# A change to a kernel

A Trainium2 kernel in Tile for eight cores. Each change is traced through the code before it is run; then its result is given, and at the end why.

## The inputs

From the reference program:

~~~python
kernel_name = 'mk_xattn_ffn_d1_seqx_r8_1ece05'
~~~

The reference program's inputs, by name, type and shape, before any split over the cores:

~~~text
x: bfloat16 [16, 256, 128]
ctx_768: bfloat16 [16, 64, 96]
L0_xattn_Wq: bfloat16 [128, 128]
L0_xattn_bq: bfloat16 [128]
L0_xattn_Wk: bfloat16 [96, 128]
L0_xattn_bk: bfloat16 [128]
L0_xattn_Wv: bfloat16 [96, 128]
L0_xattn_bv: bfloat16 [128]
L0_xattn_Wo: bfloat16 [128, 128]
L0_xattn_bo: bfloat16 [128]
L0_ffn_gate_w: bfloat16 [64, 128]
L0_ffn_gate_bias: bfloat16 [64]
L0_ffn_eg_w: bfloat16 [64, 64, 128]
L0_ffn_eu_w: bfloat16 [64, 64, 128]
L0_ffn_ed_w: bfloat16 [64, 128, 64]
L0_ffn_sg_w: bfloat16 [128, 128]
L0_ffn_su_w: bfloat16 [128, 128]
L0_ffn_sd_w: bfloat16 [128, 128]
~~~

## The kernel

This version passes the check below.

~~~python
import contextlib
import ml_dtypes
import numpy as np
import concourse.bass as bass
from concourse import mybir
from concourse.libnrt import PhysicalAddress, get_dma_mask_from_physical, logical_to_physical_core_id
BF = mybir.dt.bfloat16
F32 = mybir.dt.float32
I32 = mybir.dt.int32
ACT = mybir.ActivationFunctionType
ALU = mybir.AluOpType
AX = mybir.AxisListType
ENG = mybir.EngineType
RG = [list(range(8))]
SHARD = ("core_a", "core_b", "hbm")
SCALE = 1.0 / float(np.sqrt(8.0))
NFIX = 8
NLATE = 32 - NFIX
POOL = (0, 1, 2, 3, 4)
CACT = (5, 6, 7)
NEX = 6
LIMIT = 60.0
SAFE = "the value is a sum of one-hot products with a table of valid offsets"
def input_shard_spec():
    return {
        "x": (SHARD, None, None),
        "ctx_768": (SHARD, None, None),
        "L0_ffn_eg_w": (SHARD, None, None),
        "L0_ffn_eu_w": (SHARD, None, None),
        "L0_ffn_ed_w": (SHARD, None, None),
    }
C_SEL, C_ONE, C_M4, C_IO, C_TL, C_TU, C_EC, C_H, C_END = 0, 256, 320, 324, 388, 452, 516, 518, 534
def _consts():
    c = np.zeros((128, C_END), np.float32)
    for r in range(4):
        for hh in range(4):
            pp, s2 = divmod(hh, 2)
            o = C_SEL + pp * 128 + s2 * 64
            c[32 * r + hh, o : o + 64] = -1.0
    for p in range(128):
        s2 = p // 64
        for pp in range(2):
            o = C_ONE + pp * 32 + pp * 16 + s2 * 8
            c[p, o : o + 8] = 1.0
        c[p, C_M4 + (p % 32) // 8] = 1.0
        c[p, C_H + p // 8] = 1.0
    c[:, C_IO : C_IO + 64] = np.arange(64)[None]
    e = np.arange(64)
    c[:64, C_TL : C_TL + 64] = e[None, :] < e[:, None]
    c[:64, C_TU : C_TU + 64] = e[:, None] < e[None, :]
    c[:64, C_EC] = 128 * e
    c[:, C_EC + 1] = 1.0
    return c.astype(ml_dtypes.bfloat16)
def bc(ap, dim, n):
    shape = list(ap.shape)
    shape[dim] = n
    return ap.broadcast_to(shape)
def kernel(tc, ins, outs):
    nc = tc.nc
    out = outs[0]
    const_d = nc.inline_tensor(_consts(), name="kconst")
    ident_d = nc.inline_tensor(np.eye(128).astype(ml_dtypes.bfloat16), name="kident")
    x, ctx = ins["x"], ins["ctx_768"]
    with tc.sbuf_pool(name="sb", bufs=1) as sb:
        nc.scalar.preload_act_table_set("natural_log_exp_and_others")
        xs = sb.tile([128, 2, 2, 128], BF, name="xs")
        gu_raw = sb.tile([128, 8, 128], BF, name="gu_raw")
        d_raw = sb.tile([128, 8, 64], BF, name="d_raw")
        ctx_s = sb.tile([128, 96], BF, name="ctx_s")
        cst = sb.tile([128, C_END], BF, name="cst")
        idt = sb.tile([128, 128], BF, name="idt")
        bqf = sb.tile([128, 1], F32, name="bqf")
        wq = sb.tile([128, 128], BF, name="wq")
        wk = sb.tile([96, 128], BF, name="wk")
        wv = sb.tile([96, 128], BF, name="wv")
        wo = sb.tile([128, 128], BF, name="wo")
        bqk = sb.tile([128, 2], BF, name="bqk")
        rows = sb.tile([1, 2, 128], BF, name="rows")
        sh_raw = sb.tile([128, 3, 128], BF, name="sh_raw")
        gw_raw = sb.tile([64, 128], BF, name="gw_raw")
        gb = sb.tile([128, 64], BF, name="gb")
        gbc = sb.tile([64, 1], BF, name="gbc")
        sp = nc.sync.dma_start
        sp(out=xs[:].rearrange("p b j h -> p b (j h)"), in_=x.rearrange("b (p j) h -> p b (j h)", j=2))
        sp(out=idt[:], in_=ident_d[:, :])
        sp(out=ctx_s[:], in_=ctx.rearrange("b s c -> (b s) c"))
        sp(out=wk[:], in_=ins["L0_xattn_Wk"][:, :])
        sp(out=wq[:], in_=ins["L0_xattn_Wq"][:, :])
        sp(out=gu_raw[0:64], in_=ins["L0_ffn_eg_w"].rearrange("e i h -> i e h"))
        sp(out=gu_raw[64:128], in_=ins["L0_ffn_eu_w"].rearrange("e i h -> i e h"))
        sp(out=wv[:], in_=ins["L0_xattn_Wv"][:, :])
        sp(out=d_raw[:], in_=ins["L0_ffn_ed_w"].rearrange("e h i -> h e i"))
        sp(out=wo[:], in_=ins["L0_xattn_Wo"][:, :])
        sp(out=rows[:, 1], in_=ins["L0_xattn_bo"].rearrange("(o p) -> o p", o=1))
        sp(out=gw_raw[:], in_=ins["L0_ffn_gate_w"][:, :])
        for i, n in enumerate(("sg", "su", "sd")):
            sp(out=sh_raw[:, i], in_=ins[f"L0_ffn_{n}_w"][:, :])
        po = nc.gpsimd.dma_start
        po(out=cst[:], in_=const_d[:, :])
        po(out=bqk[:, 1:2], in_=ins["L0_xattn_bk"].rearrange("(p o) -> p o", o=1))
        po(out=bqk[:, 0:1], in_=ins["L0_xattn_bq"].rearrange("(p o) -> p o", o=1))
        po(out=rows[:, 0], in_=ins["L0_xattn_bv"].rearrange("(o p) -> o p", o=1))
        po(out=gb[:], in_=bc(ins["L0_ffn_gate_bias"].rearrange("(o e) -> o e", o=1), 0, 128))
        po(out=gbc[:], in_=ins["L0_ffn_gate_bias"].rearrange("(p o) -> p o", o=1))
        ident = idt[:]
        eps = sb.tile([128, 1], F32, name="eps")
        nc.vector.memset(eps[:], 1e-5)
        zer = sb.tile([128, 512], BF, name="zer")
        nc.vector.memset(zer[:], 0.0)
        ones1 = sb.tile([1, 128], BF, name="ones1")
        nc.vector.memset(ones1[:], 1.0)
        vbd = sb.tile([128, 2, 8, 32], BF, name="vbd")
        nc.vector.memset(vbd[:], 0.0)
        combT = sb.tile([128, 512], BF, name="combT")
        nc.vector.memset(combT[64:128], 0.0)
        ex = sb.tile([128, NFIX, 2, 64], BF, name="ex")
        nc.vector.memset(ex[64:128], 0.0)
        exl = sb.tile([128, NEX, 2, 64], BF, name="exl")
        nc.vector.memset(exl[64:128], 0.0)
        prm2 = sb.tile([128, 48], BF, name="prm2")
        nc.vector.memset(prm2[64:128], 0.0)
        biasp = sb.tile([128, 64], F32, name="biasp")
        my_gu = sb.tile([128, 1024], BF, name="my_gu")
        my_d = sb.tile([128, 1024], BF, name="my_d")
        all_gu = sb.tile([128, 8, 1024], BF, name="all_gu")
        all_d = sb.tile([128, 8, 1024], BF, name="all_d")
        w_gu = sb.tile([128, NFIX, 2, 2, 64], BF, name="w_gu")
        w_gul = sb.tile([128, NLATE, 2, 2, 64], BF, name="w_gul")
        w_d = [sb.tile([128, 128], BF, name=f"w_d{j}") for j in range(NFIX)]
        w_dl = sb.tile([128, NLATE, 128], BF, name="w_dl")
        shT = sb.tile([128, 448], BF, name="shT")
        x2h = sb.tile([128, 512], BF, name="x2h")
        res = sb.tile([128, 512], BF, name="res")
        got = [sb.tile([128, 512], BF, name=f"got{r}") for r in range(1, 8)]
        cnt_i = sb.tile([1, 2], I32, name="cnt_i")
        late_i = sb.tile([1, 48], I32, name="late_i")
        rank = sb.tile([64, 1], F32, name="rank")
        agu = all_gu[:].rearrange("p r f -> p (r f)")
        ad = all_d[:].rearrange("p r f -> p (r f)")
        def gather_gu(w, off, j, s2):
            return nc.gpsimd.tensor_copy(w[:, j, :, s2], agu[:, bass.ds(off, 128)].rearrange("p (g i) -> p g i", g=2))
        def gather_d(w, off, j, s2):
            ps = slice(64 * s2, 64 * s2 + 64)
            return nc.gpsimd.tensor_copy((w[j][ps] if isinstance(w, list) else w[ps, j]), ad[ps, bass.ds(off, 128)])
        def fetch_d(w, off, j, s2):
            ps = slice(64 * s2, 64 * s2 + 64)
            return nc.sync.dma_start(out=(w[j][ps] if isinstance(w, list) else w[ps, j]), in_=ad[ps, bass.ds(off, 128)])
        with tc.psum_pool(name="px", bufs=1) as px, tc.sbuf_pool(name="sm", bufs=1) as sm, tc.manual_schedule(engines={ENG.PE, ENG.Activation, ENG.DVE, ENG.SP, ENG.Pool}):
            def ring(shape, dt, name):
                return px.tile(shape, dt, name=name, tag="s", bufs=4)
            def one(tag, shape, dt, name):
                return px.tile(shape, dt, name=name, tag=tag, bufs=1)
            V, A, T = nc.vector, nc.scalar, nc.tensor
            x2 = px.tile([128, 4, 128], F32, name="x2")
            x2f = x2[:].rearrange("p t h -> p (t h)")
            def half(b):
                return slice(256 * b, 256 * b + 256)
            def ln_tiles(n, name):
                return [sb.tile([128, n] + sfx, F32, name=k + name) for k, sfx in (("st", [6]), ("mv", [2]), ("rs", []))]
            def rstd(rs, mv):
                A.activation(rs[:], mv[:, :, 1], ACT.Ln, bias=eps[:])
                A.activation(rs[:], rs[:], ACT.Exp, scale=-0.5)
            def warm(tag, n, cols=512):
                junk = ring([128, 512], F32, "junk") if tag == "s" else one(tag, [128, 512], F32, "junk")
                for _ in range(n):
                    T.matmul(junk[:, 0:cols], zer[:, 0:128], zer[:, 0:cols], start=True, stop=True)
            xn = sb.tile([128, 4, 128], BF, name="xn")
            xT = sb.tile([128, 512], BF, name="xT")
            qT = sb.tile([128, 512], BF, name="qT")
            kT = sb.tile([128, 2, 64], BF, name="kT")
            cT = sb.tile([96, 2, 2, 64], BF, name="cT")
            kbd = sb.tile([128, 2, 4, 64], BF, name="kbd")
            ln1 = [ln_tiles(2, f"a{b}") for b in range(2)]
            xT_ps = [None, None]
            q_ps = [None, None]
            def stats(b):
                st, mv, _ = ln1[b]
                for j in range(2):
                    V.bn_stats(st[:, j], xs[:, b, j])
                for j in range(2):
                    V.bn_aggr(mv[:, j], st[:, j])
            def norm(b, j):
                _, mv, rs = ln1[b]
                V.tensor_scalar(xn[:, 2 * b + j], xs[:, b, j], mv[:, j, 0:1], rs[:, j : j + 1], ALU.subtract, ALU.mult)
            def x_T(b):
                xT_ps[b] = ring([128, 256], BF, "xT_ps")
                for j in range(2):
                    T.transpose(xT_ps[b][:, 128 * j : 128 * j + 128], xn[:, 2 * b + j], ident)
            def q_mm(b):
                q_ps[b] = ring([128, 256], F32, "q_ps")
                T.matmul(q_ps[b][:], wq[:], xT[:, half(b)], start=True, stop=True)
            def k_bd(b):
                (G if b else V).tensor_tensor(kbd[:, b], bc(kT[:, b].unsqueeze(1), 1, 4), bc(cst[:, C_M4 : C_M4 + 4].unsqueeze(2), 2, 64), ALU.mult)
            G = nc.gpsimd
            gbf = sb.tile([64, 1], F32, name="gbf")
            r_gt = sb.tile([64, 64], F32, name="r_gt")
            r_eq = sb.tile([64, 64], F32, name="r_eq")
            prm = sb.tile([64, 64], BF, name="prm")
            ix_i = sb.tile([1, 64], I32, name="ix_i")
            rk = sb.tile([64, 1], F32, name="rk")
            stack = contextlib.ExitStack()
            G.tensor_copy(bqf[:], bqk[:, 0:1])
            cc = stack.enter_context(tc.collective(replica_groups=RG, shared_outs=[all_gu[:], all_d[:]], sems=2))
            qk_m = sb.tile([128, 3], F32, name="qk_m")
            qk_b = sb.tile([128, 1], BF, name="qk_b")
            bnd = sb.tile([1, 1], F32, name="bnd")
            bnd_i = sb.tile([1, 1], I32, name="bnd_i")
            def amax(i, ap):
                V.tensor_reduce(qk_m[:, i : i + 1], ap, AX.X, ALU.max, apply_absolute_value=True)
            warm("moe", 6)
            stats(0)
            cT_ps = one("r", [96, 128], BF, "cT_ps")
            T.transpose(cT_ps[:], ctx_s[:], ident)
            rstd(*ln1[0][:0:-1])
            A.copy(cT[:], bc(cT_ps[:].rearrange("c (b s) -> c b s", b=2).unsqueeze(2), 2, 2))
            stats(1)
            rstd(*ln1[1][:0:-1])
            T.matmul(x2f, ident, xs[:].rearrange("p b j h -> p (b j h)"), start=True, stop=True, skip_group_check=True)
            k_ps = one("c", [128, 2, 64], F32, "k_ps")
            T.matmul(k_ps[:], wk[:], cT[:, :, 0], start=True, stop=True)
            A.activation(kT[:], k_ps[:], ACT.Identity, bias=bqk[:, 1:2])
            norm(0, 0)
            norm(0, 1)
            x_T(0)
            warm("moe", 1)
            norm(1, 0)
            V.tensor_copy(xT[:, half(0)], xT_ps[0][:])
            norm(1, 1)
            q_mm(0)
            x_T(1)
            A.activation(qT[:, half(0)], q_ps[0][:], ACT.Identity, bias=bqk[:, 0:1])
            k_bd(0)
            k_bd(1)
            G.tensor_copy(gbf[:], gbc[:])
            G.tensor_scalar(r_gt[:], gb[0:64], gbf[:], None, ALU.is_gt)
            G.tensor_scalar(r_eq[:], gb[0:64], gbf[:], None, ALU.is_equal)
            amax(2, kT[:].rearrange("p b s -> p (b s)"))
            V.tensor_copy(xT[:, half(1)], xT_ps[1][:])
            tp = one("moe", [128, 8, 128], BF, "tp")
            for e in range(8):
                T.transpose(tp[:, e], gu_raw[:, e], ident)
            q_mm(1)
            amax(0, qT[:, half(0)])
            V.tensor_scalar(qT[:, half(1)], q_ps[1][:], bqf[:], None, ALU.add)
            V.tensor_copy(my_gu[:], tp[:].rearrange("p e f -> p (e f)"))
            amax(1, qT[:, half(1)])
            V.scalar_tensor_tensor(qk_b[:], qk_m[:, 0:1], qk_m[:, 1:2], qk_m[:, 2:3], ALU.max, ALU.mult)
            pT = sb.tile([128, 2, 4, 2, 256], BF, name="pT")
            def scores_T(b, r, m=None):
                rr = slice(32 * r, 32 * r + 32)
                e_ps = ring([128, 2, 256], F32, "e_ps")
                for pp in range(2):
                    T.matmul(e_ps[:, pp], kbd[rr, b, 2 * pp : 2 * pp + 2].rearrange("p h k -> p (h k)"), qT[rr, half(b)], start=True, stop=m is None, tile_position=(32 * r, 0))
                    if m is not None:
                        T.matmul(e_ps[:, pp], cst[rr, C_SEL + 128 * pp : C_SEL + 128 * pp + 128], m[rr, half(b)], start=False, stop=True, tile_position=(32 * r, 0))
                A.activation(pT[:, b, r], e_ps[:], ACT.Exp, scale=SCALE)
            for r in range(3):
                scores_T(0, r)
            warm("r", 2)
            scores_T(0, 3)
            scores_T(1, 0)
            v_ps = one("c", [128, 2, 128], F32, "v_ps")
            for b in range(2):
                T.matmul(v_ps[:, b], cT[:, b].rearrange("c u s -> c (u s)"), wv[:], start=True, stop=False)
                T.matmul(v_ps[:, b], ones1[:], rows[:, 0], start=False, stop=True)
            cc.remote_dma_broadcast_einops(all_gu[:], my_gu[:], remote_sem=cc.sems[0], repeat="R p f -> S p R f")
            G.tensor_tensor(r_eq[:], r_eq[:], cst[0:64, C_TL : C_TL + 64], ALU.mult)
            G.tensor_tensor(r_eq[:], r_eq[:], r_gt[:], ALU.add)
            G.tensor_scalar(biasp[:], gb[:], 0.5, None, ALU.add)
            scores_T(1, 1)
            bd_ps = one("r", [1, 16], F32, "bd_ps")
            T.matmul(bd_ps[:, 0:16], qk_b[:], cst[:, C_H : C_H + 16], start=True, stop=True)
            def v_bd(b):
                vv = v_ps[:, b].rearrange("k (r q d) -> k r q d", r=4, q=4)
                vb = vbd[:, b].rearrange("k p c -> k (p c)").rearrange("k (r z) -> k r z", r=4)
                for s2 in range(2):
                    ps = slice(64 * s2, 64 * s2 + 64)
                    for pp in range(2):
                        o = pp * 48 + s2 * 8
                        V.tensor_copy(vb[ps, :, o : o + 8], vv[ps, :, 2 * pp + s2])
            scores_T(1, 2)
            scores_T(1, 3)
            tp2 = one("moe", [128, 8, 128], BF, "tp2")
            for e in range(8):
                for s2 in range(2):
                    T.transpose(tp2[64 * s2 : 64 * s2 + 64, e], d_raw[:, e], ident)
            v_bd(0)
            V.tensor_reduce(bnd[:], bd_ps[:, 0:16], AX.X, ALU.max)
            V.tensor_scalar(bnd_i[:], bnd[:], LIMIT / SCALE, None, ALU.is_gt)
            v_bd(1)
            sT_ps = one("r", [128, 448], BF, "sT_ps")
            for i in range(3):
                T.transpose(sT_ps[:, 128 * i : 128 * i + 128], sh_raw[:, i], ident)
            T.transpose(sT_ps[:, 384:448], gw_raw[:], idt[0:64, 0:64])
            _, (big,) = nc.values_load_multi_w_load_instructions(bnd_i[0:1, 0:1], min_val=0, max_val=1, skip_runtime_bounds_check_because=SAFE)
            with tc.If(big > 0):
                m_sb = sb.tile([128, 4, 4, 32], BF, name="m_sb")
                mT = sb.tile([128, 512], BF, name="mT")
                V.memset(m_sb[:], 0.0)
                for b in range(2):
                    for r in range(4):
                        rr = slice(32 * r, 32 * r + 32)
                        s_ps = ring([128, 2, 256], F32, "s_ps")
                        for j in range(2):
                            t = 2 * b + j
                            T.matmul(s_ps[:, j], qT[rr, 128 * t : 128 * t + 128], kbd[rr, b].rearrange("p h k -> p (h k)"), start=True, stop=True, tile_position=(32 * r, 0))
                        V.tensor_reduce(m_sb[:, 2 * b : 2 * b + 2, r, 0:4], s_ps[:].rearrange("p j (h k) -> p j h k", h=4), AX.X, ALU.max)
                    mT_ps = ring([128, 256], BF, "mT_ps")
                    for j in range(2):
                        T.transpose(mT_ps[:, 128 * j : 128 * j + 128], m_sb[:, 2 * b + j].rearrange("p r c -> p (r c)"), ident)
                    A.copy(mT[:, half(b)], mT_ps[:])
                    for r in range(4):
                        scores_T(b, r, mT)
            at = sb.tile([128, 512], BF, name="at")
            rd = sb.tile([128, 512], F32, name="rd")
            xn2 = sb.tile([128, 4, 128], BF, name="xn2")
            ln2 = [ln_tiles(2, f"b{b}") for b in range(2)]
            hold = {}
            def attend_mm(b):
                den_ps = ring([128, 256], F32, "den_ps")
                for pp in range(2):
                    for r in range(4):
                        T.matmul(den_ps[32 * r : 32 * r + 32], cst[:, C_ONE + 32 * pp : C_ONE + 32 * pp + 32], pT[:, b, r, pp], start=(pp == 0), stop=(pp == 1), tile_position=(0, 32 * r))
                return den_ps
            def attend_v(b):
                od_ps = one("c" if b == 0 else "moe", [128, 256], F32, "od_ps")
                for pp in range(2):
                    for r in range(4):
                        T.matmul(od_ps[32 * r : 32 * r + 32], vbd[:, b, 2 * r + pp], pT[:, b, r, pp], start=(pp == 0), stop=(pp == 1), tile_position=(0, 32 * r))
                return od_ps
            def attend_ln(b, den_ps):
                A.activation(rd[:, half(b)], den_ps[:], ACT.Ln)
            def attend_rd(b):
                A.activation(rd[:, half(b)], rd[:, half(b)], ACT.Exp, scale=-1.0)
            def attend(b, od_ps):
                V.tensor_tensor(at[:, half(b)], od_ps[:], rd[:, half(b)], ALU.mult)
            def x2_add(b):
                for t in (2 * b, 2 * b + 1):
                    T.matmul(x2[:, t], at[:, 128 * t : 128 * t + 128], wo[:], start=False, stop=True, skip_group_check=True)
            def ln2_stats(b):
                st, mv, rs = ln2[b]
                for j in range(2):
                    V.bn_stats(st[:, j], x2[:, 2 * b + j])
                for j in range(2):
                    V.bn_aggr(mv[:, j], st[:, j])
                rstd(rs, mv)
            def xn2_op(b, j):
                _, mv, rs = ln2[b]
                V.tensor_scalar(xn2[:, 2 * b + j], x2[:, 2 * b + j], mv[:, j, 0:1], rs[:, j : j + 1], ALU.subtract, ALU.mult)
            with stack:
                V.tensor_reduce(rank[:], r_eq[:], AX.X, ALU.add)
                V.tensor_scalar(prm[:], cst[0:64, C_IO : C_IO + 64], rank[:], None, ALU.is_equal)
                V.tensor_copy(my_d[:], tp2[:].rearrange("p e f -> p (e f)"))
                V.tensor_scalar(rk[:], rank[:], float(2 * NFIX), None, ALU.is_ge)
                A.copy(shT[:], sT_ps[:])
                den = [attend_mm(b) for b in range(2)]
                od = [attend_v(0)]
                od.append(attend_v(1))
                ix_ps = one("r", [1, 64], F32, "ix_ps")
                T.matmul(ix_ps[:], cst[0:64, C_EC : C_EC + 1], prm[:], start=True, stop=True)
                for b in range(2):
                    attend_ln(b, den[b])
                for b in range(2):
                    attend_rd(b)
                attend(0, od[0])
                for t in range(4):
                    T.matmul(x2[:, t], ones1[:], rows[:, 1], start=False, stop=True, skip_group_check=True)
                warm("s", 1)
                x2_add(0)
                attend(1, od[1])
                V.tensor_copy(ix_i[:], ix_ps[:])
                x2_add(1)
                ln2_stats(0)
                ln2_stats(1)
                xn2_op(0, 0)
                xn2_op(0, 1)
                xn2_op(1, 0)
                A.preload_act_table_set("silu_and_others")
                warm("c", 4)
                cc.remote_dma_broadcast_einops(all_d[:], my_d[:], remote_sem=cc.sems[1], repeat="R p f -> S p R f")
                nc.gpsimd.tensor_copy(ex[0:64], bc(prm[:, 0 : 2 * NFIX].rearrange("p (j s) -> p j s", s=2).unsqueeze(3), 3, 64))
                cc.wait_inc(cc.sems[0], 16, acquire=[all_gu[:]])
                cc.wait_inc(cc.sems[1], 16, acquire=[all_d[:]])
            th = sb.tile([128, 4, 64], F32, name="th")
            sc = sb.tile([128, 4, 64], F32, name="sc")
            gm = sb.tile([128, 4, 8], F32, name="gm")
            g8 = sb.tile([128, 4, 8], F32, name="g8")
            gk = sb.tile([128, 4, 8], F32, name="gk")
            ms = sb.tile([128, 4, 64], F32, name="ms")
            t8 = sb.tile([128, 4, 8], F32, name="t8")
            ssum = sb.tile([128, 4], F32, name="ssum")
            rsum = sb.tile([128, 4], F32, name="rsum")
            sel = sb.tile([128, 4, 64], F32, name="sel")
            comb = sb.tile([128, 4, 64], BF, name="comb")
            x2T = [None, None]
            def bt(b):
                return slice(2 * b, 2 * b + 2)
            def to_h(b):
                x2T[b] = ring([128, 256], BF, "x2T_ps")
                for j in range(2):
                    T.transpose(x2T[b][:, 128 * j : 128 * j + 128], xn2[:, 2 * b + j], ident)
            def logits(b):
                V.tensor_copy(x2h[:, half(b)], x2T[b][:])
                lg = one("c" if b == 0 else "moe", [128, 2, 64], F32, "lg")
                for j in range(2):
                    t = 2 * b + j
                    T.matmul(lg[:, j], x2h[:, 128 * t : 128 * t + 128], shT[:, 384:448], start=True, stop=True)
                A.activation(th[:, bt(b)], lg[:], ACT.Tanh, scale=0.5)
            def r_sc(b):
                V.scalar_tensor_tensor(sc[:, bt(b)], th[:, bt(b)], 0.5, bc(biasp[:].unsqueeze(1), 1, 2), ALU.mult, ALU.add)
            def r_gm(b):
                V.tensor_reduce(gm[:, bt(b)], sc[:, bt(b)].rearrange("p t (g e) -> p t g e", g=8), AX.X, ALU.max)
            def r_g8(b):
                for t in (2 * b, 2 * b + 1):
                    V.max(g8[:, t], gm[:, t])
            def r_gk(b):
                V.tensor_tensor(gk[:, bt(b)], gm[:, bt(b)], bc(g8[:, bt(b), 3:4], 2, 8), ALU.is_ge)
            def r_ms(b):
                V.tensor_tensor(ms[:, bt(b)].rearrange("p t (g e) -> p (t g) e", g=8), sc[:, bt(b)].rearrange("p t (g e) -> p (t g) e", g=8), bc(gk[:, bt(b)].rearrange("p t g -> p (t g)").unsqueeze(2), 2, 8), ALU.mult)
            def r_t8(b):
                for t in (2 * b, 2 * b + 1):
                    V.max(t8[:, t], ms[:, t])
            def r_sum(b):
                V.tensor_reduce(ssum[:, bt(b)], t8[:, bt(b), 0:6], AX.X, ALU.add)
            def r_sel(b):
                for t in (2 * b, 2 * b + 1):
                    V.scalar_tensor_tensor(sel[:, t], ms[:, t], t8[:, t, 5:6], ms[:, t], ALU.is_ge, ALU.mult)
            def r_eps(b):
                V.tensor_scalar(ssum[:, bt(b)], ssum[:, bt(b)], 1e-8, None, ALU.add)
            def r_rec(b):
                V.reciprocal(rsum[:, bt(b)], ssum[:, bt(b)])
            def r_comb(b):
                for t in (2 * b, 2 * b + 1):
                    V.tensor_scalar(comb[:, t], sel[:, t], rsum[:, t : t + 1], None, ALU.mult)
            def r_combT(b):
                cbT_ps = one("moe" if b else "r", [64, 256], BF, "cbT_ps")
                for j in range(2):
                    T.transpose(cbT_ps[:, 128 * j : 128 * j + 128], comb[:, 2 * b + j], ident)
                V.tensor_copy(combT[0:64, half(b)], cbT_ps[:])
            s_sb = [sm.tile([128, 512], BF, name=f"s_sb{i}") for i in range(NFIX + 2)]
            u_sb = [sm.tile([128, 512], BF, name=f"u_sb{i}") for i in range(NFIX + 1)]
            su_sb = [sm.tile([128, 512], BF, name=f"su_sb{i}") for i in range(NFIX)]
            c_sb = [sm.tile([128, 512], BF, name=f"c_sb{i}") for i in range(3)]
            cu_sb = [sm.tile([128, 512], BF, name=f"cu_sb{i}") for i in range(4)]
            h_sb = [sm.tile([128, 512], BF, name=f"h_sb{i}") for i in range(5)]
            h_sh = sm.tile([128, 512], BF, name="h_sh")
            g_t, u_t, c_t = {}, {}, {}
            def wgu(w, j, g):
                return w[:, j, g].rearrange("p s i -> p (s i)")
            def s_of(j):
                return s_sb[NFIX if j < 0 else j][:]
            def gu_mm(j, t, g):
                t[j] = ring([128, 512], F32, "gu_ps")
                T.matmul(t[j][:], shT[:, 128 * g : 128 * g + 128] if j < 0 else wgu(w_gu, j, g), x2h[:], start=True, stop=True)
            def g_mm(j):
                gu_mm(j, g_t, 0)
            def u_mm(j):
                gu_mm(j, u_t, 1)
            def silu(j):
                A.activation(s_of(j), g_t[j][:], ACT.Silu)
            def pre(j):
                g_mm(j)
                u_mm(j)
                evac(j)
            def evac(j):
                silu(j)
                A.copy(u_sb[j if j >= 0 else NFIX][:], u_t[j][:])
                if j in POOL:
                    nc.gpsimd.tensor_tensor(su_sb[j][:], u_sb[j][:], s_of(j), ALU.mult)
            def cmb(j):
                c_t[j] = ring([128, 512], F32, "c_ps") if j in CACT else one(("c", "moe", "c", "moe", "r")[j], [128, 512], F32, "c_ps")
                T.matmul(c_t[j][:], ex[:, j].rearrange("p s f -> p (s f)"), combT[:], start=True, stop=True)
                if j in CACT:
                    A.copy(c_sb[(j + 1) % 3][:], c_t[j][:])
            def hid(j):
                V.tensor_tensor(h_sb[j % 5][:], (c_sb[(j + 1) % 3] if j in CACT else c_t[j])[:], su_sb[j][:], ALU.mult)
            def gate(j):
                V.tensor_tensor(su_sb[j][:], u_sb[j][:], s_of(j), ALU.mult)
            def down(j):
                for t in range(4):
                    h = (h_sh if j < 0 else h_sb[j % 5])[:, 128 * t : 128 * t + 128]
                    T.matmul(x2[:, t], h, shT[:, 256:384] if j < 0 else w_d[j][:], start=False, stop=True, skip_group_check=True)
            _, offs_po = nc.values_load_multi_w_load_instructions(ix_i[0:1, 0 : 2 * NFIX], engines=[ENG.Pool], min_val=0, max_val=63 * 128, skip_runtime_bounds_check_because=SAFE)
            for s in range(2 * NFIX):
                gather_gu(w_gu, offs_po[s], s // 2, s % 2)
            _, offs_sp = nc.values_load_multi_w_load_instructions(ix_i[0:1, 0 : 2 * NFIX], engines=[ENG.SP], min_val=0, max_val=63 * 128, skip_runtime_bounds_check_because=SAFE)
            for j in range(NFIX):
                fetch_d(w_d, offs_sp[2 * j], j, 0)
            for j in range(6, NFIX):
                fetch_d(w_d, offs_sp[2 * j + 1], j, 1)
            to_h(0)
            xn2_op(1, 1)
            to_h(1)
            logits(0)
            logits(1)
            r_sc(0)
            r_gm(0)
            pre(-1)
            r_g8(0)
            r_sc(1)
            r_gk(0)
            r_gm(1)
            r_ms(0)
            r_g8(1)
            pre(0)
            r_t8(0)
            r_gk(1)
            r_sum(0)
            r_ms(1)
            r_sel(0)
            r_eps(0)
            r_t8(1)
            r_rec(0)
            pre(1)
            for j in range(3):
                gather_d(w_d, offs_po[2 * j + 1], j, 1)
            pre(2)
            r_sum(1)
            r_comb(0)
            r_sel(1)
            r_eps(1)
            r_rec(1)
            pre(3)
            r_combT(0)
            r_comb(1)
            pre(4)
            for j in range(3, 6):
                gather_d(w_d, offs_po[2 * j + 1], j, 1)
            r_combT(1)
            lt = one("r", [64, 64], F32, "lt")
            act_f = sb.tile([64, 1], F32, name="act_f")
            act_b = sb.tile([64, 1], BF, name="act_b")
            pos = sb.tile([64, 1], F32, name="pos")
            for t in range(4):
                T.matmul(lt[:, 0:1], comb[:, t], cst[:, C_EC + 1 : C_EC + 2], start=(t == 0), stop=(t == 3))
            g_mm(5)
            cmb(0)
            cmb(1)
            u_mm(5)
            evac(5)
            V.scalar_tensor_tensor(act_f[:], lt[:, 0:1], 0.0, rk[:], ALU.is_gt, ALU.mult)
            V.tensor_copy(act_b[:], act_f[:])
            V.tensor_tensor(h_sh[:], u_sb[NFIX][:], s_of(-1), ALU.mult)
            lp = one("r", [64, 64], F32, "lp")
            T.matmul(lp[:, 0:1], cst[0:64, C_TU : C_TU + 64], act_b[:], start=True, stop=True)
            hid(0)
            pre(6)
            cmb(2)
            hid(1)
            V.tensor_copy(pos[:], lp[:, 0:1])
            V.tensor_scalar(prm2[0:64], cst[0:64, C_IO : C_IO + 48], pos[:], act_f[:], ALU.is_equal, ALU.mult)
            pre(7)
            cmb(3)
            hid(2)
            li = one("r", [1, 64], F32, "li")
            T.matmul(li[:, 0:48], cst[0:64, C_EC : C_EC + 1], prm2[0:64], start=True, stop=True)
            T.matmul(li[:, 48:49], act_b[:], cst[0:64, C_EC + 1 : C_EC + 2], start=True, stop=True)
            cmb(5)
            gate(5)
            V.tensor_scalar(cnt_i[:, 0:1], li[:, 48:49], 1.0, None, ALU.max)
            V.tensor_copy(late_i[:], li[:, 0:48])
            down(-1)
            cmb(6)
            cmb(4)
            A.copy(exl[0:64], bc(prm2[0:64, 0 : 2 * NEX].rearrange("p (j s) -> p j s", s=2).unsqueeze(3), 3, 64))
            down(0)
            cmb(7)
            for j in range(3, NFIX):
                if j + 1 == NFIX:
                    _, (n,) = nc.values_load_multi_w_load_instructions(cnt_i[0:1, 0:1], min_val=1, max_val=48, skip_runtime_bounds_check_because=SAFE)
                if j < NFIX - 2:
                    down(j - 2)
                hid(j)
                if j < 5:
                    gate(j + 3)
            gp, up, cp = [None] * 2, [None] * 2, [None] * 2
            for i in range(2):
                gp[i], up[i] = ring([128, 512], F32, "g_l"), ring([128, 512], F32, "u_l")
                cp[i] = one("moe" if i else "c", [128, 512], F32, "c_l")
            sl = s_sb[NFIX:] + s_sb[:2]
            s_w, s_wd, s_pe, s_pc, s_a, s_cu, s_h, s_x2, s_done, s_hp = (tc.alloc_semaphore(n) for n in ("s_w", "s_wd", "s_pe", "s_pc", "s_a", "s_cu", "s_h", "s_x2", "s_done", "s_hp"))
            s_d = [tc.alloc_semaphore(f"s_d{i}") for i in range(8)]
            fin = [t[:] for t in (w_dl, w_gul, *w_d[4:], x2h, combT, all_gu, all_d, prm2, exl, x2, res, *h_sb, late_i, *gp, *up, *cp, *sl, *c_sb[:2], *cu_sb)]
            with tc.tile_critical(name="late", done={(s_done, 1): fin}):
                regs = {}
                def late_down(k, ts=range(4), sem=None, count=None):
                    nc.tensor.wait_ge(s_wd, k + 1)
                    nc.tensor.wait_ge(s_d[k % 8], 16 * (k // 8 + 1))
                    nc.tensor.wait_ge(sem or s_h, count or k + 1)
                    for t in ts:
                        m = nc.tensor.matmul(x2[:, t], h_sb[(NFIX + k) % 5][:, 128 * t : 128 * t + 128], w_dl[:, k], start=False, stop=True, skip_group_check=True)
                    return m
                def item_down(k):
                    late_down(k) if k >= 0 else down(NFIX + k)
                def late_h(k, parts=1, eng=nc.vector, sem=s_h):
                    eng.wait_ge(s_a, 2 * k + 2)
                    for i in range(parts):
                        eng.wait_ge(s_cu, k + 1 + (i if eng is nc.vector else 0))
                        cols = slice(512 // parts * i, 512 // parts * (i + 1))
                        eng.tensor_tensor(h_sb[(NFIX + k) % 5][:, cols], sl[k % 4][:, cols], cu_sb[k % 4][:, cols], ALU.mult).then_inc(sem, 1)
                def late_c(k):
                    c = cp[k % 2]
                    if k >= 2:
                        nc.tensor.wait_ge(s_a, 2 * k - 3)
                    if k < NEX:
                        m = nc.tensor.matmul(c[:], exl[:, k].rearrange("p s f -> p (s f)"), combT[:], start=True, stop=True)
                    else:
                        for s2 in range(2):
                            m = nc.tensor.matmul(c[64 * s2 : 64 * s2 + 64], bc(prm2[:, 2 * k + s2 : 2 * k + s2 + 1], 1, 64), combT[:], start=True, stop=True, tile_position=(0, 64 * s2))
                    m.then_inc(s_pc, 1)
                def late_pair(k):
                    b = k % 2
                    if k % 8 == 0:
                        for eng in (ENG.Pool, ENG.SP):
                            _, v = nc.values_load_multi_w_load_instructions(late_i[0:1, 2 * k : 2 * k + 16], engines=[eng], min_val=0, max_val=63 * 128, skip_runtime_bounds_check_because=SAFE)
                            regs.update({(eng, 2 * k + i): v[i] for i in range(16)})
                    if k % 2 == 0:
                        for i in (k, k + 1):
                            gather_gu(w_gul, regs[ENG.Pool, 2 * i], i, 0)
                            gather_gu(w_gul, regs[ENG.Pool, 2 * i + 1], i, 1).then_inc(s_w, 1)
                        nc.gpsimd.wait_ge(s_w, k + 2)
                        for i in (k, k + 1):
                            gather_d(w_dl, regs[ENG.Pool, 2 * i + 1], i, 1).then_inc(s_wd, 1)
                        nc.gpsimd.wait_ge(s_wd, k + 2)
                    if k >= 8:
                        nc.sync.wait_ge(s_pe, 2 * (k - 4) + 1)
                    fetch_d(w_dl, regs[ENG.SP, 2 * k], k, 0).then_inc(s_d[k % 8], 16)
                    if k == 0:
                        late_c(0)
                    nc.tensor.wait_ge(s_w, k + 1)
                    if k >= 2:
                        nc.tensor.wait_ge(s_a, 2 * k - 2)
                    nc.tensor.matmul(gp[b][:], wgu(w_gul, k, 0), x2h[:], start=True, stop=True).then_inc(s_pe, 1)
                    if k >= 2:
                        nc.tensor.wait_ge(s_cu, k - 1)
                    nc.tensor.matmul(up[b][:], wgu(w_gul, k, 1), x2h[:], start=True, stop=True).then_inc(s_pe, 1)
                    if k + 1 < NLATE:
                        late_c(k + 1)
                    item_down(k - 4)
                    nc.scalar.wait_ge(s_pc, k + 1)
                    if k >= 2:
                        nc.scalar.wait_ge(s_cu, k - 1)
                    nc.scalar.copy(c_sb[b][:], cp[b][:]).then_inc(s_a, 1)
                    nc.scalar.wait_ge(s_pe, 2 * k + 1)
                    if k >= 4:
                        nc.scalar.wait_ge(s_h, k - 3)
                    nc.scalar.activation(sl[k % 4][:], gp[b][:], ACT.Silu).then_inc(s_a, 1)
                def late_cu(k, parts=1):
                    nc.vector.wait_ge(s_a, 2 * k + 1)
                    nc.vector.wait_ge(s_pe, 2 * k + 2)
                    if k >= 4:
                        nc.vector.wait_ge(s_h, k - 3)
                    for i in range(parts):
                        cols = slice(512 // parts * i, 512 // parts * (i + 1))
                        nc.vector.tensor_tensor(cu_sb[k % 4][:, cols], up[k % 2][:, cols], c_sb[k % 2][:, cols], ALU.mult).then_inc(s_cu, 1)
                def last_down(k):
                    late_cu(k, 2)
                    if k:
                        late_h(k - 1, 2, eng=nc.gpsimd, sem=s_hp)
                    late_h(k, 2)
                    for i in (3, 2):
                        item_down(k - i)
                    if not k:
                        item_down(-1)
                    for i in range(2):
                        if k:
                            late_down(k - 1, (2 * i, 2 * i + 1), s_hp, i + 1)
                        m = late_down(k, (2 * i, 2 * i + 1), count=max(k, 1) + i)
                    m.then_inc(s_x2, 1)
                    nc.vector.wait_ge(s_x2, 1)
                    nc.vector.tensor_copy(res[:], x2f).then_inc(s_done, 1)
                def late(k):
                    late_pair(k)
                    if k + 1 == NLATE:
                        return last_down(k)
                    with nc.If(n <= 2 * (k + 1)):
                        last_down(k)
                    with nc.Else():
                        late_cu(k)
                        if k:
                            late_h(k - 1)
                        late(k + 1)
                    for eng in (nc.gpsimd, nc.tensor, nc.scalar, nc.vector, nc.sync):
                        eng.nop(nofuse=True)
                late(0)
            with tc.collective(replica_groups=RG, shared_outs=[t[:] for t in got], sems=7) as cc:
                for arm in tc.SwitchCoreId([ENG.Pool, ENG.SP, ENG.Activation]):
                    rank0 = arm.logical - arm.logical % 8
                    r = arm.logical - rank0
                    def mask(a, b):
                        return get_dma_mask_from_physical(*(logical_to_physical_core_id(rank0 + k, arm.node_id_4) for k in (a, b)))
                    if r:
                        pa = PhysicalAddress.from_phys(logical_to_physical_core_id(rank0, arm.node_id_4), node_id=arm.node_id_4)
                        cc.remote_dma(got[r - 1][:], res[:], remote_sem=cc.sems[r - 1], pid=pa.pnc, routing_id=pa.rid, dma_engine_mask=mask(r, 0))
                    else:
                        cc.wait_entry_barrier(synchronizes=[got[0][:]])
                        for k, eng in zip((0, 1, 4, 5, 2, 3, 6, 7), (nc.sync, nc.sync, nc.scalar, nc.scalar, nc.sync, nc.scalar, nc.sync, nc.scalar)):
                            if k:
                                cc.wait_inc(cc.sems[k - 1], mask(k, 0).bit_count(), acquire=[got[k - 1][:]])
                            eng.dma_start(
                                out=out[2 * k : 2 * k + 2].rearrange("b (p j) h -> p b (j h)", j=2),
                                in_=(got[k - 1] if k else res)[:].rearrange("p (b f) -> p b f", b=2))
~~~

## The check

Each version is built for the chip and then run in the instruction-level simulator with its race detector on. The run must end, and the outputs must be finite and agree with the reference within bounds. A version can fail by a data race, a semaphore race, a deadlock, NaN or inf, wrong values, a read of memory that it has not written, or a refusal by the build. The simulator fills memory that was never written with NaN and refuses most reads of bytes that still belong to an earlier tile. Tile gives a tile its slot at its first write; tiles of one tag take their slots in the order in which the code first writes them, while other ready work may be reordered; a deadlock over slots is found when the kernel is built. The race detector takes semaphore waits and drains, with what follows from them, as order. Queue order serves between TensorE's matmuls and transposes, except in the row-tile case below; on another engine it does not order a compute instruction's write after an earlier compute instruction's read, whatever the distance. It also counts as data races, when nothing orders them, two engines on one PSUM bank and 32-partition quadrant, reads included; two matmuls from different row tiles of one tiling mode into one bank and quadrant; and two Pool instructions in which different Q7 cores both read or both write the same 16 partitions, the cores being counted from each operand's start partition. A wait on an engine's compute instruction covers its earlier compute instructions. Most reads of SBUF or PSUM bytes last written under another tensor's name are refused, padding included.

## Change 1, to the kernel above

~~~diff
--- before.py
+++ after.py
@@ -151,8 +151,9 @@
             def one(tag, shape, dt, name):
                 return px.tile(shape, dt, name=name, tag=tag, bufs=1)
             V, A, T = nc.vector, nc.scalar, nc.tensor
-            x2 = px.tile([128, 4, 128], F32, name="x2")
-            x2f = x2[:].rearrange("p t h -> p (t h)")
+            x2s = [px.tile([128, 512], F32, name=f"x2_{i}") for i in range(2)]
+            def x2(t):
+                return x2s[t // 2][:, t % 2 * 128 : t % 2 * 128 + 128]
             def half(b):
                 return slice(256 * b, 256 * b + 256)
             def ln_tiles(n, name):
@@ -209,13 +210,14 @@
                 V.tensor_reduce(qk_m[:, i : i + 1], ap, AX.X, ALU.max, apply_absolute_value=True)
             warm("moe", 6)
             stats(0)
-            cT_ps = one("r", [96, 128], BF, "cT_ps")
+            cT_ps = one("moe", [96, 128], BF, "cT_ps")
             T.transpose(cT_ps[:], ctx_s[:], ident)
             rstd(*ln1[0][:0:-1])
             A.copy(cT[:], bc(cT_ps[:].rearrange("c (b s) -> c b s", b=2).unsqueeze(2), 2, 2))
             stats(1)
             rstd(*ln1[1][:0:-1])
-            T.matmul(x2f, ident, xs[:].rearrange("p b j h -> p (b j h)"), start=True, stop=True, skip_group_check=True)
+            for i in range(2):
+                T.matmul(x2s[i][:, 0:256], ident, xs[:].rearrange("p b j h -> p (b j h)")[:, half(i)], start=True, stop=True, skip_group_check=True)
             k_ps = one("c", [128, 2, 64], F32, "k_ps")
             T.matmul(k_ps[:], wk[:], cT[:, :, 0], start=True, stop=True)
             A.activation(kT[:], k_ps[:], ACT.Identity, bias=bqk[:, 1:2])
@@ -256,7 +258,7 @@
                 A.activation(pT[:, b, r], e_ps[:], ACT.Exp, scale=SCALE)
             for r in range(3):
                 scores_T(0, r)
-            warm("r", 2)
+            warm("moe", 2)
             scores_T(0, 3)
             scores_T(1, 0)
             v_ps = one("c", [128, 2, 128], F32, "v_ps")
@@ -268,7 +270,7 @@
             G.tensor_tensor(r_eq[:], r_eq[:], r_gt[:], ALU.add)
             G.tensor_scalar(biasp[:], gb[:], 0.5, None, ALU.add)
             scores_T(1, 1)
-            bd_ps = one("r", [1, 16], F32, "bd_ps")
+            bd_ps = one("moe", [1, 16], F32, "bd_ps")
             T.matmul(bd_ps[:, 0:16], qk_b[:], cst[:, C_H : C_H + 16], start=True, stop=True)
             def v_bd(b):
                 vv = v_ps[:, b].rearrange("k (r q d) -> k r q d", r=4, q=4)
@@ -288,7 +290,7 @@
             V.tensor_reduce(bnd[:], bd_ps[:, 0:16], AX.X, ALU.max)
             V.tensor_scalar(bnd_i[:], bnd[:], LIMIT / SCALE, None, ALU.is_gt)
             v_bd(1)
-            sT_ps = one("r", [128, 448], BF, "sT_ps")
+            sT_ps = one("moe", [128, 448], BF, "sT_ps")
             for i in range(3):
                 T.transpose(sT_ps[:, 128 * i : 128 * i + 128], sh_raw[:, i], ident)
             T.transpose(sT_ps[:, 384:448], gw_raw[:], idt[0:64, 0:64])
@@ -336,17 +338,17 @@
                 V.tensor_tensor(at[:, half(b)], od_ps[:], rd[:, half(b)], ALU.mult)
             def x2_add(b):
                 for t in (2 * b, 2 * b + 1):
-                    T.matmul(x2[:, t], at[:, 128 * t : 128 * t + 128], wo[:], start=False, stop=True, skip_group_check=True)
+                    T.matmul(x2(t), at[:, 128 * t : 128 * t + 128], wo[:], start=False, stop=True, skip_group_check=True)
             def ln2_stats(b):
                 st, mv, rs = ln2[b]
                 for j in range(2):
-                    V.bn_stats(st[:, j], x2[:, 2 * b + j])
+                    V.bn_stats(st[:, j], x2(2 * b + j))
                 for j in range(2):
                     V.bn_aggr(mv[:, j], st[:, j])
                 rstd(rs, mv)
             def xn2_op(b, j):
                 _, mv, rs = ln2[b]
-                V.tensor_scalar(xn2[:, 2 * b + j], x2[:, 2 * b + j], mv[:, j, 0:1], rs[:, j : j + 1], ALU.subtract, ALU.mult)
+                V.tensor_scalar(xn2[:, 2 * b + j], x2(2 * b + j), mv[:, j, 0:1], rs[:, j : j + 1], ALU.subtract, ALU.mult)
             with stack:
                 V.tensor_reduce(rank[:], r_eq[:], AX.X, ALU.add)
                 V.tensor_scalar(prm[:], cst[0:64, C_IO : C_IO + 64], rank[:], None, ALU.is_equal)
@@ -356,7 +358,7 @@
                 den = [attend_mm(b) for b in range(2)]
                 od = [attend_v(0)]
                 od.append(attend_v(1))
-                ix_ps = one("r", [1, 64], F32, "ix_ps")
+                ix_ps = one("c", [1, 64], F32, "ix_ps")
                 T.matmul(ix_ps[:], cst[0:64, C_EC : C_EC + 1], prm[:], start=True, stop=True)
                 for b in range(2):
                     attend_ln(b, den[b])
@@ -364,7 +366,7 @@
                     attend_rd(b)
                 attend(0, od[0])
                 for t in range(4):
-                    T.matmul(x2[:, t], ones1[:], rows[:, 1], start=False, stop=True, skip_group_check=True)
+                    T.matmul(x2(t), ones1[:], rows[:, 1], start=False, stop=True, skip_group_check=True)
                 warm("s", 1)
                 x2_add(0)
                 attend(1, od[1])
@@ -433,7 +435,7 @@
                 for t in (2 * b, 2 * b + 1):
                     V.tensor_scalar(comb[:, t], sel[:, t], rsum[:, t : t + 1], None, ALU.mult)
             def r_combT(b):
-                cbT_ps = one("moe" if b else "r", [64, 256], BF, "cbT_ps")
+                cbT_ps = one("moe" if b else "c", [64, 256], BF, "cbT_ps")
                 for j in range(2):
                     T.transpose(cbT_ps[:, 128 * j : 128 * j + 128], comb[:, 2 * b + j], ident)
                 V.tensor_copy(combT[0:64, half(b)], cbT_ps[:])
@@ -468,7 +470,7 @@
                 if j in POOL:
                     nc.gpsimd.tensor_tensor(su_sb[j][:], u_sb[j][:], s_of(j), ALU.mult)
             def cmb(j):
-                c_t[j] = ring([128, 512], F32, "c_ps") if j in CACT else one(("c", "moe", "c", "moe", "r")[j], [128, 512], F32, "c_ps")
+                c_t[j] = ring([128, 512], F32, "c_ps") if j in CACT else one(("c", "moe", "c", "moe", "c")[j], [128, 512], F32, "c_ps")
                 T.matmul(c_t[j][:], ex[:, j].rearrange("p s f -> p (s f)"), combT[:], start=True, stop=True)
                 if j in CACT:
                     A.copy(c_sb[(j + 1) % 3][:], c_t[j][:])
@@ -479,7 +481,7 @@
             def down(j):
                 for t in range(4):
                     h = (h_sh if j < 0 else h_sb[j % 5])[:, 128 * t : 128 * t + 128]
-                    T.matmul(x2[:, t], h, shT[:, 256:384] if j < 0 else w_d[j][:], start=False, stop=True, skip_group_check=True)
+                    T.matmul(x2(t), h, shT[:, 256:384] if j < 0 else w_d[j][:], start=False, stop=True, skip_group_check=True)
             _, offs_po = nc.values_load_multi_w_load_instructions(ix_i[0:1, 0 : 2 * NFIX], engines=[ENG.Pool], min_val=0, max_val=63 * 128, skip_runtime_bounds_check_because=SAFE)
             for s in range(2 * NFIX):
                 gather_gu(w_gu, offs_po[s], s // 2, s % 2)
@@ -527,7 +529,7 @@
             for j in range(3, 6):
                 gather_d(w_d, offs_po[2 * j + 1], j, 1)
             r_combT(1)
-            lt = one("r", [64, 64], F32, "lt")
+            lt = one("moe", [64, 64], F32, "lt")
             act_f = sb.tile([64, 1], F32, name="act_f")
             act_b = sb.tile([64, 1], BF, name="act_b")
             pos = sb.tile([64, 1], F32, name="pos")
@@ -541,7 +543,7 @@
             V.scalar_tensor_tensor(act_f[:], lt[:, 0:1], 0.0, rk[:], ALU.is_gt, ALU.mult)
             V.tensor_copy(act_b[:], act_f[:])
             V.tensor_tensor(h_sh[:], u_sb[NFIX][:], s_of(-1), ALU.mult)
-            lp = one("r", [64, 64], F32, "lp")
+            lp = one("c", [64, 64], F32, "lp")
             T.matmul(lp[:, 0:1], cst[0:64, C_TU : C_TU + 64], act_b[:], start=True, stop=True)
             hid(0)
             pre(6)
@@ -552,7 +554,7 @@
             pre(7)
             cmb(3)
             hid(2)
-            li = one("r", [1, 64], F32, "li")
+            li = one("moe", [1, 64], F32, "li")
             T.matmul(li[:, 0:48], cst[0:64, C_EC : C_EC + 1], prm2[0:64], start=True, stop=True)
             T.matmul(li[:, 48:49], act_b[:], cst[0:64, C_EC + 1 : C_EC + 2], start=True, stop=True)
             cmb(5)
@@ -580,15 +582,15 @@
             sl = s_sb[NFIX:] + s_sb[:2]
             s_w, s_wd, s_pe, s_pc, s_a, s_cu, s_h, s_x2, s_done, s_hp = (tc.alloc_semaphore(n) for n in ("s_w", "s_wd", "s_pe", "s_pc", "s_a", "s_cu", "s_h", "s_x2", "s_done", "s_hp"))
             s_d = [tc.alloc_semaphore(f"s_d{i}") for i in range(8)]
-            fin = [t[:] for t in (w_dl, w_gul, *w_d[4:], x2h, combT, all_gu, all_d, prm2, exl, x2, res, *h_sb, late_i, *gp, *up, *cp, *sl, *c_sb[:2], *cu_sb)]
-            with tc.tile_critical(name="late", done={(s_done, 1): fin}):
+            fin = [t[:] for t in (w_dl, w_gul, *w_d[4:], x2h, combT, all_gu, all_d, prm2, exl, *x2s, res, *h_sb, late_i, *gp, *up, *cp, *sl, *c_sb[:2], *cu_sb)]
+            with tc.tile_critical(name="late", done={(s_done, 2): fin}):
                 regs = {}
                 def late_down(k, ts=range(4), sem=None, count=None):
                     nc.tensor.wait_ge(s_wd, k + 1)
                     nc.tensor.wait_ge(s_d[k % 8], 16 * (k // 8 + 1))
                     nc.tensor.wait_ge(sem or s_h, count or k + 1)
                     for t in ts:
-                        m = nc.tensor.matmul(x2[:, t], h_sb[(NFIX + k) % 5][:, 128 * t : 128 * t + 128], w_dl[:, k], start=False, stop=True, skip_group_check=True)
+                        m = nc.tensor.matmul(x2(t), h_sb[(NFIX + k) % 5][:, 128 * t : 128 * t + 128], w_dl[:, k], start=False, stop=True, skip_group_check=True)
                     return m
                 def item_down(k):
                     late_down(k) if k >= 0 else down(NFIX + k)
@@ -665,10 +667,11 @@
                     for i in range(2):
                         if k:
                             late_down(k - 1, (2 * i, 2 * i + 1), s_hp, i + 1)
-                        m = late_down(k, (2 * i, 2 * i + 1), count=max(k, 1) + i)
-                    m.then_inc(s_x2, 1)
+                        late_down(k, (2 * i, 2 * i + 1), count=max(k, 1) + i).then_inc(s_x2, 1)
                     nc.vector.wait_ge(s_x2, 1)
-                    nc.vector.tensor_copy(res[:], x2f).then_inc(s_done, 1)
+                    nc.vector.tensor_copy(res[:, half(0)], x2s[0][:, 0:256]).then_inc(s_done, 1)
+                    nc.scalar.wait_ge(s_x2, 2)
+                    nc.scalar.copy(res[:, half(1)], x2s[1][:, 0:256]).then_inc(s_done, 1)
                 def late(k):
                     late_pair(k)
                     if k + 1 == NLATE:
~~~

### Trace

1. The diff, hunk by hunk.
 - `x2` becomes two PSUM tiles, `x2_0` and `x2_1`, one bank each, with an accessor `x2(t)`.
 - `cT_ps` moves from tag "r" to "moe", and the residual matmul is split in two.
 - `warm("r", 2)`, `bd_ps` and `sT_ps` move to "moe".
 - `x2_add`, `ln2_stats`, `xn2_op`, the `rows` bias matmuls, `down` and `late_down` use `x2(t)`.
 - `ix_ps`, `cbT_ps` for b=0, `c_t[4]` and `lp` move to "c".
 - `lt` and `li` move to "moe".
 - `fin` lists `*x2s`, and the done value becomes `(s_done, 2)`.
 - The tail increments `s_x2` twice and evacuates on VectorE and ScalarE.

2. Bank count. Before: `x2` 1, ring "s" 4, "c" 1, "moe" 1, "r" 1, which is 8. After: `x2_0` and `x2_1` 2, "s" 4, "c" 1, "moe" 1, which is 8. No "r" user is left, since the tuple in `cmb` now reads `("c", "moe", "c", "moe", "c")`. PSUM has 8 banks per partition, so space closes.

3. x2 addressing. t=0 gives `x2s[0][:, 0:128]`, t=1 `[:, 128:256]`, t=2 `x2s[1][:, 0:128]`, t=3 `[:, 128:256]`. The opening matmuls write columns 0:256 of each tile with `start=True`, from `half(0)` and `half(1)` of `xs`. This covers every column read later. Each start clears only its own bank's bits, so the later `start=False` adds accumulate. Values are sound here.

4. Tail. `late_down(k, (0, 1))` touches only bank `x2_0`, and `late_down(k - 1, (0, 1))` comes before it on TensorE. The older `item_down` calls come earlier still. Matmuls complete in program order by the Trainium skill's TensorE page, so `s_x2` 1 covers every write into `x2_0`. VectorE then reads `x2_0` while TensorE writes `x2_1`, a different bank. ScalarE waits for 2. The two copies write disjoint halves of `res`, and each increments `s_done`, giving 2. The tail closes.

5. Slots of "moe", early part. The order of first writes is junk(6), `cT_ps`, junk(1), `tp`, junk(2), `bd_ps`, `tp2`, `sT_ps`, `od_ps`(1).
 - Does junk(2) wait too long? It needs the `my_gu` copy of `tp`. The VectorE work before that copy needs `q_ps[1]`, and `q_mm(1)` precedes the warm-up on TensorE. It closes.
 - `tp2` needs `bd_ps` free, which is the `bnd` reduce. VectorE reaches that after `v_bd(0)`, which reads `v_ps`, already written. It closes, although the reader stands later in the text.

6. `sT_ps` after `tp2`. The slot is freed by the only reader of `tp2`, `V.tensor_copy(my_d[:], tp2[:]...)`. That line is inside `with stack:`, after `with tc.If(big > 0)`. The `sT_ps` transposes stand before the If. Can the copy go first? The section is under `tc.manual_schedule` for all five engines. With each engine kept in the written order, TensorE must issue the `sT_ps` transposes before its part of the If, and VectorE reaches the `my_d` copy only after the If. An If is scheduled as one discrete unit, and its body uses both engines (`T.matmul(s_ps...)`, `V.tensor_reduce(m_sb...)`). So the chain is: `sT_ps` waits for the copy, the copy waits for the If, and the If waits for `sT_ps`. That is a cycle. Formerly `sT_ps` followed `bd_ps` on "r", and the reduce that frees that slot stands before the If.

7. The remaining "c" and "moe" tiles.
 - `od_ps`(1) waits for `A.copy(shT[:], sT_ps[:])`, which waits for nothing later.
 - `ix_ps` on "c" waits for `attend(0, od[0])`. That needs `rd`, whose `den_ps` matmuls come earlier on TensorE. It closes.
 - `warm("c", 4)` waits for the `ix_i` copy, which VectorE reaches after `attend(1)`. It closes.
 - `lg`(0) and `cbT_ps`(0) on "c", and `lg`(1), `cbT_ps`(1) and `lt` on "moe", are each freed by a reader already written.
 - `c_t[1]` on "moe" waits for the `act_f` read of `lt`. This is VectorE's next operation after `r_combT(1)`, and it needs only `lt` and `rk`. It closes.
 - `lp` on "c" waits for `hid(0)`, which needs `c_t[0]` and `su_sb[0]`, and not `lp`. It closes.
 - `c_t[2]` waits for the `pos` copy, which comes after `hid(1)` on VectorE. It closes.
 - `c_t[3]` on "moe" waits for `hid(1)`. It closes.

8. `li` on "moe". The previous "moe" tile is `c_t[3]`, whose only reader is `hid(3)`, since 3 is not in `CACT`. VectorE's written order from there is `hid(2)`, `gate(5)`, `V.tensor_scalar(cnt_i[:, 0:1], li[:, 48:49], ...)`, `V.tensor_copy(late_i[:], li[:, 0:48])`, then the loop starting `for j in range(3, NFIX)` with `hid(3)`. So `li`'s first matmul needs the slot that `hid(3)` frees. `hid(3)` stands behind two VectorE reads of `li`, and those reads need the `li` matmul. This is a second cycle, and it needs no argument about the If. Formerly `li` was on "r" behind `lp`, which is freed by `pos`.

9. `c_t[4]` on "c" waits for `hid(2)`, which is before `cnt_i` on VectorE, so it adds nothing. `cp[0]` and `cp[1]` follow on "c" and "moe" after the loop and are not reached.

10. Weighing. The numerics, the bank count and the tail copies hold. Two slot cycles stand: `sT_ps` behind `tp2` across the If, and `li` behind `c_t[3]` with its own readers ahead of `hid(3)`. Both follow from the written engine order. The first could only be avoided if TensorE work moved across the If, and the second, with these tags and this order of first writes, only if VectorE ran `hid(3)` early, against the manual schedule. The forecast is a deadlock over PSUM slots, found while the kernel is built, with the `sT_ps` cycle met first.

Verdict before the run: it deadlocks (chance of passing: 3 in 100).

### Result

The version deadlocked.

~~~text
concourse.bass_interp.DeadlockException: Deadlock detected!
Tile sT_ps_357 (needed by I-358, InstMatmult from kernel.py::295) is waiting for a slot of tag 'moe' of pool 'px' (bufs=1); all of that tag's slots are held by tp2_330.
If the tiles on a line above must be live at the same time, raise bufs= for their tag or give some of them another tag.
Core 0, ins I-359, InstMatmult from kernel.py::295 deadlocked waiting for instruction I-358, InstMatmult from kernel.py::295 to start in instruction I-359
Core 0, ins I-360, InstMatmult from kernel.py::295 deadlocked waiting for instruction I-359, InstMatmult from kernel.py::295 to start in instruction I-360
Core 0, ins I-361, InstMatmult from kernel.py::296 deadlocked waiting for instruction I-359, InstMatmult from kernel.py::295 to start in instruction I-361
Core 0, ins I-361, InstMatmult from kernel.py::296 deadlocked waiting for instruction I-358, InstMatmult from kernel.py::295 to start in instruction I-361
Core 0, ins I-365, InstTensorLoad from kernel.py::297 deadlocked waiting for instruction I-361, InstMatmult from kernel.py::296 to start in instruction I-365
Core 0, ins I-369, BassTileConditionalBlock from kernel.py::298 deadlocked waiting for instruction I-365, InstTensorLoad from kernel.py::297 to start in instruction I-369
Core 0, ins I-470, InstTensorReduce from kernel.py::353 deadlocked waiting for instruction I-369, BassTileConditionalBlock from kernel.py::298 to start in instruction I-470
Core 0, ins I-471, InstTensorScalarPtr from kernel.py::354 deadlocked waiting for instruction I-470, InstTensorReduce 
~~~

## Trying a fix

Step 6 found this cycle: `sT_ps_357`, needed by I-358, waits for 'moe' held by `tp2_330`, and conditional block I-369 holds VectorE's I-470 behind it. The message is cut at I-471. Step 8's `li` cycle is the same slip. Both tiles need slots freed by earlier reads: "c".

~~~diff
--- before.py
+++ after.py
@@ -291,5 +291,5 @@
             V.tensor_scalar(bnd_i[:], bnd[:], LIMIT / SCALE, None, ALU.is_gt)
             v_bd(1)
-            sT_ps = one("moe", [128, 448], BF, "sT_ps")
+            sT_ps = one("c", [128, 448], BF, "sT_ps")
             for i in range(3):
                 T.transpose(sT_ps[:, 128 * i : 128 * i + 128], sh_raw[:, i], ident)
@@ -555,5 +555,5 @@
             cmb(3)
             hid(2)
-            li = one("moe", [1, 64], F32, "li")
+            li = one("c", [1, 64], F32, "li")
             T.matmul(li[:, 0:48], cst[0:64, C_EC : C_EC + 1], prm2[0:64], start=True, stop=True)
             T.matmul(li[:, 48:49], act_b[:], cst[0:64, C_EC + 1 : C_EC + 2], start=True, stop=True)
~~~

On "c", `sT_ps` follows `v_ps`, freed by `v_bd(1)` before the If, and `li` follows `c_t[2]`, freed by `hid(2)` before `cnt_i`. `od_ps`(0) then waits for the `shT` copy, `od_ps`(1) for `my_d`, and `c_t[4]` for `late_i`; each reader can run first. The bank total stays 8. The remaining risk is a fault in the split tail, whose two-count `s_done` has not yet been run. A pass is likely. Chance of passing: 87 in 100.

The patched version passed the check.

The run confirms the combined patch under the check; the patched version was not run on a chip. The slot cycle is cured. The split of `x2`, the removal of tag "r" and the split tail stay; only the tags of `sT_ps` and `li` differ from change 1. No run tested the `li` line alone, so its need rests on the code. Against the kernel before the change, `od_ps`(0) has a new wait, for the `shT` copy. The wait of `c_t[4]` for `late_i` is not new: there `c_t[4]` followed `li` on "r". Writing the `my_d` copy before the `sT_ps` transposes was another place to mend the first cycle; no run tried it.

## Why change 1 failed

Rule, from the code and the message: under `tc.manual_schedule` these engines keep their written order, and the If goes as one unit. A tile first written before the If, by an engine that takes part in the If, therefore cannot wait for a slot freed only after it. In the kernel before the change `sT_ps` followed `bd_ps` on "r", freed by the `bnd` reduce before the If.

On a chip. The build stops while the instructions are being ordered, so no program exists and nothing reaches a chip.

The trace in hindsight. The forecast was right, and step 6 decided it. The load that the message shows between the transposes and the If is not named in that step.

Step 7 has one false phrase: `lg`(0) is listed among tiles "each freed by a reader already written". The previous "c" tile is the `junk` of `warm("c", 4)`, which nothing reads; only its matmuls have to end. No fault follows from it.

The second cycle, of step 8, holds in the code but no run reached it: the build stopped at the first, and the patched version moves both tiles at once. Step 10 says that the first cycle could "only be avoided if TensorE work moved across the If", which is too narrow: moving the `my_d` copy on VectorE ahead of the If would also have broken it, and so did another tag for `sT_ps` in the patched version.

To carry over. When PSUM tiles are merged onto fewer single-slot tags under a manual schedule, list each tag's tiles in order of first write and check that the last use of each stands, on its own engine, before anything that depends on the next tile's write, taking an If between them as one unit.
